# A change to a kernel

A Trainium2 kernel in Tile for eight cores. Each change is traced through the code before it is run; then its result is given, and at the end why.

## The inputs

From the reference program:

~~~python
kernel_name = 'mk_flamingo_gated_d2_seqx_r4_5221c4'
~~~

The reference program's inputs, by name, type and shape, before any split over the cores:

~~~text
x: bfloat16 [32, 128, 1024]
ctx_4096: bfloat16 [32, 128, 1024]
g_xattn: bfloat16 [2]
g_ffn: bfloat16 [2]
L0_ffn_A_w: bfloat16 [512, 1024]
L0_ffn_B_w: bfloat16 [1024, 512]
L0_ffn_Wq_w: bfloat16 [16, 1024]
L0_ffn_keys: bfloat16 [64, 16]
L1_xattn_Wq: bfloat16 [128, 128]
L1_xattn_bq: bfloat16 [128]
L1_xattn_Wk: bfloat16 [128, 128]
L1_xattn_bk: bfloat16 [128]
L1_xattn_Wv: bfloat16 [128, 128]
L1_xattn_bv: bfloat16 [128]
L1_xattn_Wo: bfloat16 [128, 128]
L1_xattn_bo: bfloat16 [128]
L1_ffn_w_gate: bfloat16 [512, 1024]
L1_ffn_s_wgate: bfloat16 [512]
L1_ffn_w_up: bfloat16 [512, 1024]
L1_ffn_s_wup: bfloat16 [512]
L1_ffn_w_down: bfloat16 [1024, 512]
L1_ffn_s_wdown: bfloat16 [1024]
L1_ffn_inv_gate: bfloat16 [1024]
L1_ffn_inv_up: bfloat16 [1024]
L1_ffn_inv_inter: bfloat16 [512]
~~~

## The kernel

This version passes the check below. Parts that the changes do not touch are left out, as marked.

~~~python
import concourse.bass as bass
import concourse.replica_groups as rg
from concourse import mybir
from concourse.libnrt import ArmIdentity, logical_to_physical_core_id
AF = mybir.ActivationFunctionType
ALU = mybir.AluOpType
AX = mybir.AxisListType
E = mybir.EngineType
bf16 = mybir.dt.bfloat16
f16 = mybir.dt.float16
f32 = mybir.dt.float32
i32 = mybir.dt.int32
AXES = ("core_a", "core_b", "hbm")
NB = 4
N = 1024
NBLK = 65
MAGIC = 1536.0
NEG = -30000.0
class Op:
    def __init__(self, eng, name, fn, args, kw):
        self.eng, self.name, self.fn, self.args, self.kw = eng, name, fn, args, kw
        aps = [a for a in args if isinstance(a, bass.AP)]
        kaps = {k: a for k, a in kw.items() if isinstance(a, bass.AP)}
        outs = [kaps.pop("out")] if "out" in kaps else [aps.pop(0)]
        if "accum_out" in kaps:
            outs.append(kaps.pop("accum_out"))
        self.outs, self.ins = outs, aps + list(kaps.values())
    def __call__(self):
        return self.fn(*self.args, **self.kw)
class Eng:
    def __init__(self, eng, real):
        self.eng, self.real = eng, real
    def __getattr__(self, name):
        fn = getattr(self.real, name)
        return lambda *a, **k: Op(self.eng, name, fn, a, k)
def _free(ap):
    n = 1
    for d in ap.shape[1:]:
        n *= d
    return n
def _cost(op):
    o, n = op.outs[0], _free(op.outs[0])
    aps = op.outs + op.ins
    big = [a for a in aps if _free(a) > 1]
    psum = any(a.space == bass.MemoryType.PSUM for a in aps)
    wide = any(a.dtype in (f32, i32) for a in big)
    if op.eng == "SP":
        return max(1160, 2 * n * o.shape[0] / 256) if op.kw.get("transpose") else 385
    if op.eng == "ACT":
        if op.name == "dma_start":
            return 385
        return 52 + 0.832 * n + (0 if op.ins[0].space == bass.MemoryType.PSUM else 43) + 93 * (len(op.ins) - 1)
    if op.eng == "POOL":
        if op.name == "tensor_tensor":
            return 505 if n == 1 else 130 + 1.9 * n
        return 20 + 0.84 * n if op.name == "memset" else 130 + 1.2 * n
    m = max(_free(a) for a in aps)
    if op.name == "reciprocal":
        return 70 + 6.3 * n
    if op.name == "memset":
        return 20 + (1.02 if wide else 0.33) * n
    if op.name in ("tensor_reduce", "bn_stats", "max", "match_replace"):
        return 64 + 1.06 * m
    if op.name == "tensor_tensor":
        return 64 + (1.05 if psum or wide else 0.53) * m
    if op.name == "scalar_tensor_tensor":
        return 64 + 1.06 * m + 61 * (len(op.ins) == 3)
    c = 64 + 61 * (op.name == "tensor_scalar" and len(op.ins) > 1)
    if psum:
        return c + (1.05 if wide else 0.53) * m
    return c + (0.53 if wide or len(op.outs) > 1 else 0.265 + 0.06 * (len(op.ins) > 2)) * m
class Stream:
    def __init__(self, gen, rank):
        self.gen, self.rank, self.head, self.last, self.ok = gen, rank, None, 0.0, 0
class Sched:
    def __init__(self, inputs):
        self.free, self.dma, self.use, self.key, self.cover, self.inputs = {}, 0.0, {}, {}, {}, inputs
        self.ring, self.scatter, self.last, self.warm, self.cols = [], set(), 0.0, None, {}
    def span(self, ap):
        t = ap.tensor
        key = self.key.get(t.name, t.name)
        if ap.space == bass.MemoryType.DRAM:
            return key, 0, 1, 0, 1
        dims = list(ap.ap)[1:]
        size = mybir.dt.size(ap.dtype)
        pitch = list(ap.ap)[0][0]
        lo = ap.offset % pitch if pitch else ap.offset
        p = ap.offset // pitch if pitch else 0
        return key, lo * size, (lo + sum(st * (n - 1) for st, n in dims) + 1) * size, p, p + ap.shape[0]
    def ready(self, op):
        t = self.ring[0] if op.name == "dma_start" and len(self.ring) == 8 else 0.0
        for aps, w in ((op.outs, True), (op.ins, False)):
            for a in aps:
                key, lo, hi, p, q = self.span(a)
                for l, h, pl, ph, end, eng, wrote in self.use.get(key, ()):
                    if l < hi and lo < h and pl < q and p < ph and (w or wrote):
                        t = max(t, end + ((60 if eng == "DVE" else 0) if eng == op.eng else 160))
        return t
    def written(self, op):
        for a in op.ins:
            if a.tensor.name not in self.inputs:
                key, lo, hi, _, _ = self.span(a)
                for l, h in sorted(self.cover.get(key, ())):
                    if l <= lo:
                        lo = max(lo, h)
                if lo < hi:
                    return False
        return True
    def known(self, st):
        while st.ok < len(st.head) and self.written(st.head[st.ok]):
            st.ok += 1
        return st.ok == len(st.head)
    def note(self, op, end):
        for aps, w in ((op.outs, True), (op.ins, False)):
            for a in aps:
                key, lo, hi, p, q = self.span(a)
                us = self.use.setdefault(key, [])
                if w:
                    self.cover.setdefault(key, set()).add((lo, hi))
                    us[:] = [u for u in us if not (lo <= u[0] and u[1] <= hi and p <= u[2] and u[3] <= q)]
                us.append((lo, hi, p, q, end, op.eng, w))
                del us[:-40]
    def pe_time(self, t, n, count=0.0):
        k = int(t / 3413.3)
        warm, streak = self.cols.get(k - 1, 0) >= 3060, self.cols.get(k - 2, 0) >= 3060
        self.cols[k] = self.cols.get(k, 0) + count
        return max(26.0, n / ((1.95 if streak else 2.4) if warm else 1.2) + 2)
    def issue(self, op, start, first=True):
        if op.eng == "PE":
            gap = start - self.free.get("PE", 0.0)
            while first and self.warm and gap > 400 and self.pe_time(self.free["PE"], 256) + 100 < gap:
                t = self.free["PE"]
                self.free["PE"] = t + self.pe_time(t, 256, 256)
                gap = start - self.free["PE"]
                self.warm()
            n = _free(op.ins[-1]) if op.name == "matmul" else 128
            c = self.pe_time(start, n, n * op.ins[0].shape[0] / 128)
        else:
            c = _cost(op)
        print('ZZ ev', op.eng, round(start), round(c), op.name, op.outs[0].tensor.name)
        op()
        self.free[op.eng] = start + c
        end = start + c
        if op.name == "dma_start":
            a = op.outs[0]
            nbytes = 2
            for d in a.shape:
                nbytes *= d
            t = nbytes / (292 if op.kw.get("transpose") else 180 if a.space == bass.MemoryType.DRAM else 340) + 20
            if self.span(a)[0] in self.scatter:
                t = 455
            self.dma = max(self.dma, start + c + 650) + t
            end = self.dma + 700
            self.ring = self.ring[-7:] + [end]
        self.note(op, end)
        self.last = start
    def spawn(self, gen):
        st = Stream(gen, self.cur.rank)
        st.last = self.last
        self.live.append(st)
        self.step(st)
    def step(self, st):
        self.cur, self.last, cur, last = st, st.last, self.cur, self.last
        try:
            h, st.ok = next(st.gen), 0
            st.head = [h] if isinstance(h, Op) else h
        except StopIteration:
            self.live.remove(st)
        self.cur, self.last = cur, last
    def run(self, streams):
        self.cur = None
        self.live = [Stream(g, k) for k, g in enumerate(streams)]
        for st in list(self.live):
            self.step(st)
        while self.live:
            best = None
            for st in sorted(self.live, key=lambda st: st.rank):
                h = st.head
                if isinstance(h, float):
                    start = h
                elif callable(h):
                    if not h():
                        continue
                    start = -1.0
                elif not self.known(st):
                    continue
                elif isinstance(h, tuple):
                    starts = [max(self.free.get(o.eng, 0.0), self.ready(o)) for o in h]
                    start, _, pick = min(zip(starts, h, range(9)), key=lambda x: x[0] + _cost(x[1]) + 200 * (x[1].eng == "DVE"))
                    st.pick = pick
                else:
                    start = max(self.free.get(h[0].eng, 0.0), self.ready(h[0]))
                if best is None or start < best[0] - 1e-6:
                    best = (start, st)
            assert best is not None, "streams wait for each other"
            st = best[1]
            if isinstance(st.head, tuple):
                st.head = [st.head[st.pick]]
            if isinstance(st.head, list):
                for op in st.head:
                    self.issue(op, max(self.free.get(op.eng, 0.0), self.ready(op)), op is st.head[0])
                st.last = self.last
            self.step(st)
def input_shard_spec():
    return {"x": (AXES, None, None), "ctx_4096": (AXES, None, None)}
def _arm_of(arm, r):
    return ArmIdentity(logical_to_physical_core_id(arm.logical - arm.logical % 8 + r, 0), n=128)
def kernel(tc, ins, outs):
    nc = tc.nc
    V, A, G, T, S = (Eng("DVE", nc.vector), Eng("ACT", nc.scalar), Eng("POOL", nc.gpsimd), Eng("PE", nc.tensor),
                     Eng("SP", nc.sync))
    sched = Sched({ap[:].tensor.name for ap in ins.values()})
    out = outs[0]
    with (
# ... lines 215 to 218 left out
        tc.tile_pool(name="dram", bufs=1, space=bass.MemoryType.DRAM) as dp,
        tc.psum_pool(name="ps", bufs=1) as pp,
    ):
        free = {kind: [f"{kind}{k}" for k in range(n)] for kind, n in (("K", 7), ("p", 4), ("f", 6), ("w", 21), ("h", 9), ("r", 20))}
        pools = {"K": pp, "w": wp, "h": wp, "r": wp}
        warm_ps = pp.tile([128, 512], f32, name="warm_ps")
        slots = []
        finites = cp.tile([128, 6, 128], f16, name="finites")
        def finite():
            yield sched.last
            yield lambda: len(free["f"]) > 0
            tag = free["f"].pop(0)
            ap = finites[:, int(tag[1]), :]
            slots.append((ap, tag))
            return ap
        def take(kind, shape, dt, name):
            yield sched.last
            yield lambda: len(free[kind]) > 0
            tag = min(free[kind], key=lambda k: max((u[4] for u in sched.use.get(k, ())), default=0.0))
            free[kind].remove(tag)
            t = pools[kind].tile(shape, dt, name=name, tag=tag)
            sched.key[t[:].tensor.name] = tag
            return t
        def bank(shape, dt, name):
            return take("K", shape, dt, name)
        def slot(shape, dt, name):
            yield sched.last
            yield lambda: len(free["p"]) > 0
            tag = free["p"].pop(0)
            k = 256 + 64 * int(tag[1])
            n = shape[1] * (shape[2] if len(shape) > 2 else 1)
            ap = warm_ps[0:shape[0], k:k + 64].bitcast(dt)[:, 0:n]
            if len(shape) > 2:
                ap = ap.rearrange("p (a b) -> p a b", b=shape[2])
            slots.append((ap, tag))
            return ap
        def work(shape, dt, name):
            return take("w", shape, dt, name)
        def half(shape, dt, name):
            return take("h", shape, dt, name)
        def row(p, dt, name, n=64):
            return take("r", [p, n], dt, name)
        def drop(*tiles):
            for t in tiles:
                k = next((k for k, (ap, _) in enumerate(slots) if ap is t), None)
                if k is not None:
                    tag = slots.pop(k)[1]
                    free[tag[0]].append(tag)
                    continue
                tag = sched.key[t[:].tensor.name]
                free[tag[0]].append(tag)
        def const(shape, dt, name):
            return cp.tile(shape, dt, name=name)
        def wT(rows, cols, name):
            return const([128, cols // 128, rows], bf16, name)
        ctxp = [rp.tile([128, 1152], bf16, name=f"ctxp{b}") for b in range(NB)]
        xs_in = [rp.tile([128, N], bf16, name=f"x{b}") for b in range(NB)]
        ctxT = {}
        wraw, WT = const([128, 4, 128], bf16, "wraw"), const([128, 4, 128], bf16, "WT")
        WkT, WvT, WqT0, WoT0 = (WT[:, k, :] for k in range(4))
# ... lines 279 to 284 left out
        prow = const([128, 2, 128], bf16, "prow")
        bk, bq, bo, gt = (const([128, n], f32, t) for t, n in (("bk", 1), ("bq", 1), ("bo", 1), ("gt", 4)))
        bvrow = const([128, 128], bf16, "bvrow")
        ivg, ivu, ivi = const([128, N], bf16, "ivg"), const([128, N], bf16, "ivu"), const([128, 512], bf16, "ivi")
        sw = {}
        keys = const([64, 16], bf16, "keys")
        keysT, MT = const([16, 64], bf16, "keysT"), const([128, 8, 64], bf16, "MT")
        WqT, WoT = const([128, 128], f16, "WqT"), const([128, 128], f16, "WoT")
        mhalf = const([128, 1], f32, "mhalf")
        kx = [rp.tile([128, NBLK, 128], f16, name=f"kx{j}") for j in range(2)]
        vx = rp.tile([128, NBLK, 128], f16, name="vx")
        vscr = [dp.tile([NBLK * 16, 128], f16, name=f"vscr{j}") for j in range(NB)]
        sched.scatter = {t[:].tensor.name for t in (*kx, vx)}
        class Fl(set):
            def add(self, x):
                print("ZZ flag", x, round(sched.last))
                set.add(self, x)
        flags = Fl()
        def has(*fs):
            return lambda: all(f in flags for f in fs)
        def load_T(t, name):
            return S.dma_start(out=t[:], in_=ins[name][:, :], transpose=True)
        def loads():
            for b in range(NB):
                ctxT[b] = yield from work([128, 8, 128], bf16, "ctxT")
                yield S.dma_start(out=ctxp[b][:, 9:9 + N], in_=ins["ctx_4096"][b])
                yield S.dma_start(out=xs_in[b][:], in_=ins["x"][b])
                yield S.dma_start(out=ctxT[b][:], in_=ins["ctx_4096"][b], transpose=True)
                flags.add(f"in{b}")
            yield load_T(AT, "L0_ffn_A_w")
            yield load_T(BT, "L0_ffn_B_w")
        def loads2():
            yield float(20000)
            yield load_T(gT, "L1_ffn_w_gate")
            yield float(26000)
            yield load_T(uT, "L1_ffn_w_up")
            yield float(32000)
            yield load_T(dT, "L1_ffn_w_down")
        def dequant():
            yield has("sw")
            for w, nm, n in ((gT, "s_wgate", 8), (uT, "s_wup", 8), (dT, "s_wdown", 4)):
                for k in range(n):
                    yield G.tensor_tensor(w[:, k, :].bitcast(f16), w[:, k, :], sw[nm][:], ALU.mult)
                drop(sw[nm])
            flags.add("dequant")
        def zero(t):
            for k in range(5):
                yield G.memset(t[:, 13 * k:13 * k + 13, :].rearrange("p a b -> p (a b)").bitcast(i32), 0)
        def masks():
            ones = yield from work([128, 1024], bf16, "ones")
            yield V.memset(ones[:].bitcast(i32), 0x3F803F80)
            yield V.memset(finites[:].rearrange("p a b -> p (a b)").bitcast(i32), 0)
            for b in range(NB):
                yield V.memset(ctxp[b][:, 0:9], 0.0)
                yield V.memset(ctxp[b][:, 9 + N:], 0.0)
            yield G.affine_select(out=idn[:], in_=ones[:, 0:128], compare_op=ALU.is_equal, fill=0.0, base=0,
                                  pattern=[[-1, 128]], channel_multiplier=1)
            yield V.tensor_copy(idh[:], idn[:])
            yield V.memset(mhalf[:], -0.5)
            yield G.affine_select(out=sel[:].rearrange("p a (h d) -> p a h d", d=16),
                                  in_=ones[:].rearrange("p (a h d) -> p a h d", a=8, h=8),
                                  compare_op=ALU.is_equal, fill=0.0, base=0,
                                  pattern=[[-8, 8], [-1, 8], [0, 16]], channel_multiplier=1)
            for t, n, pat in ((blockm, 128, [[-16, 8], [0, 16]]), (headsel, 8, [[-16, 8]])):
                yield G.affine_select(out=t[:], in_=ones[:, 0:n], compare_op=ALU.is_ge, fill=0.0, base=0,
                                      pattern=pat, channel_multiplier=1)
                yield G.affine_select(out=t[:], in_=t[:], compare_op=ALU.is_ge, fill=0.0, base=15,
                                      pattern=[[-p[0], p[1]] for p in pat], channel_multiplier=-1)
            drop(ones)
            yield from zero(kx[0])
            pi, pi2 = const([128, 1], i32, "pi"), const([128, 1], i32, "pi2")
            yield G.iota(pi[:], pattern=[[0, 1]], base=0, channel_multiplier=1)
            yield V.tensor_scalar(pi2[:], pi[:], 15, None, ALU.bitwise_and)
            pif, ri = const([128, 1], f32, "pif"), const([128, 32], i32, "ri")
            yield V.tensor_copy(pif[:], pi2[:])
            yield G.iota(ri[:], pattern=[[1, 32]], base=0, channel_multiplier=0)
            rf, m1 = const([128, 32], f32, "rf"), const([128, 32], f32, "m1")
            yield V.tensor_copy(rf[:], ri[:])
            yield V.tensor_scalar(rf[:], rf[:], pif[:, 0:1], None, ALU.subtract)
            yield V.tensor_scalar(m1[:], rf[:], 0.0, NEG, ALU.is_lt, ALU.mult)
            yield V.tensor_scalar(rf[:], rf[:], 15.5, NEG, ALU.is_gt, ALU.mult)
            m64 = const([128, 64], bf16, "m64")
            for j in range(2):
                yield V.tensor_tensor(m64[:, 32 * j:32 * j + 32], m1[:], rf[:], ALU.add)
            for par in range(2):
                yield V.tensor_copy(band[:, par, :].rearrange("p (a b) -> p a b", b=32),
                                    m64[:, 16 * par:16 * par + 32].unsqueeze(1).to_broadcast([128, 8, 32]))
            sched.warm = lambda: nc.tensor.matmul(warm_ps[:, 0:256], idn[:], band[:, 0, :], start=True, stop=True)
            yield V.memset(prow[:], 0.0)
            yield V.memset(prow[0:1, 0, 0:9], -1.0)
            yield V.memset(prow[0:1, 1, 9:128], -1.0)
            flags.add("prow")
            for t in (vx, kx[1]):
                yield from zero(t)
        def vectors():
            raw = {n: const([128, 1], bf16, n + "r") for n in ("bk", "bq", "bo", "bv")}
            graw = const([128, 4], bf16, "graw")
            yield A.dma_start(out=graw[:, 0:2], in_=ins["g_xattn"][:].partition_broadcast(128))
            yield A.dma_start(out=graw[:, 2:4], in_=ins["g_ffn"][:].partition_broadcast(128))
            yield A.activation(gt[:], graw[:], AF.Tanh)
            for k, n in enumerate(("Wk", "Wv", "Wq", "Wo")):
                yield A.dma_start(out=wraw[:, k, :], in_=ins["L1_xattn_" + n][:, :])
            W_ps = yield from bank([128, 4, 128], bf16, "W_ps")
            yield [T.transpose(W_ps[:, k, :], wraw[:, k, :], idn[:]) for k in range(4)]
            yield V.tensor_copy(WT[:], W_ps[:])
            drop(W_ps)
            for n, t in raw.items():
                yield S.dma_start(out=t[:], in_=ins["L1_xattn_" + n][:].unsqueeze(1))
            yield V.memset(bvrow[:], 0.0)
            yield S.dma_start(out=bvrow[0:1, :], in_=ins["L1_xattn_bv"][:].unsqueeze(0))
            flags.add("bvrow")
            yield S.dma_start(out=keys[:], in_=ins["L0_ffn_keys"][:, :])
            yield V.tensor_copy(bk[:], raw["bk"][:])
            yield V.tensor_scalar(bq[:], raw["bq"][:], 0.25, None, ALU.mult)
            wq16 = yield from work([16, 1024], bf16, "wq16")
            yield S.dma_start(out=wq16[:], in_=ins["L0_ffn_Wq_w"][:, :])
            kT_ps = yield from slot([16, 64], bf16, "kT_ps")
            yield T.transpose(kT_ps[:], keys[:], idn[0:64, 0:64])
            yield V.tensor_copy(keysT[:], kT_ps[:])
            drop(kT_ps)
            MT_ps = yield from bank([128, 8, 64], f32, "MT_ps")
            yield [T.matmul(MT_ps[:, k, :], wq16[:, 128 * k:128 * k + 128], keysT[:], start=True, stop=True)
                   for k in range(8)]
            yield V.tensor_copy(MT[:], MT_ps[:])
            drop(MT_ps, wq16)
            yield V.tensor_scalar(WqT[:], WqT0, 0.25, None, ALU.mult)
            yield V.tensor_scalar(WoT[:], WoT0, gt[:, 1:2], None, ALU.mult)
            wb_ps = yield from slot([128, 1], f32, "wb_ps")
            yield T.matmul(wb_ps[:], WoT0, raw["bv"][:], start=True, stop=True)
            bo0 = const([128, 1], f32, "bo0")
            yield V.tensor_copy(bo0[:], raw["bo"][:])
            yield V.scalar_tensor_tensor(bo[:], wb_ps[:], bo0[:, 0:1], gt[:, 1:2], ALU.add, ALU.mult)
            drop(wb_ps)
            yield float(14000)
            for n, k in (("s_wgate", 512), ("s_wup", 512), ("s_wdown", N)):
                sw[n] = yield from work([128, k], bf16, n)
                yield S.dma_start(out=sw[n][:], in_=ins["L1_ffn_" + n][:].partition_broadcast(128))
            flags.add("sw")
            for n, t in (("inv_gate", ivg), ("inv_up", ivu), ("inv_inter", ivi)):
                yield S.dma_start(out=t[:], in_=ins["L1_ffn_" + n][:].partition_broadcast(128))
        def small(b, name, n=1):
            return sp.tile([128, n], f32, name=f"{name}{b}")
        HALVES = [slice(0, 512), slice(512, 1024)]
        def copy(out, in_, add=0.0):
            if isinstance(add, float):
                return (A.activation(out, in_, AF.Copy, bias=add),
                        V.tensor_scalar(out, in_, add, None, ALU.add) if add else V.tensor_copy(out, in_))
            return A.activation(out, in_, AF.Identity, bias=add), V.tensor_scalar(out, in_, add, None, ALU.add)
        def ln_apply(b, xt, sums, name):
            nm32 = small(b, name + "nm32")
            yield V.tensor_scalar(nm32[:], sums[:, 0:1], sums[:, 1:2], -1.0 / (32 * N), ALU.add, ALU.mult)
            nm = small(b, name + "nm")
            yield V.tensor_scalar(nm[:], nm32[:], 32.0, None, ALU.mult)
            xn = yield from work([128, N], bf16 if name == "f1" else f16, "xn")
            var = small(b, name + "var")
            yield A.activation(xn[:], xt[:], AF.Square, bias=nm32[:, 0:1], scale=1.0 / 32.0, accum_out=var[:])
            r = yield from rstd_of(b, var[:], name)
            if name == "f1":
                yield V.tensor_scalar(xn[:], xt[:], nm[:, 0:1], r[:, 0:1], ALU.add, ALU.mult)
            else:
                nmr = small(b, name + "nmr")
                yield V.tensor_tensor(nmr[:], nm[:], r[:], ALU.mult)
                yield (A.activation(xn[:], xt[:], AF.Identity, bias=nmr[:, 0:1], scale=r[:, 0:1]),
                       V.tensor_scalar(xn[:], xt[:], nm[:, 0:1], r[:, 0:1], ALU.add, ALU.mult))
            return xn
        def rstd_of(b, var, name):
            v = small(b, name + "v")
            yield V.tensor_scalar(v[:], var, 1e-5, None, ALU.add)
            r = small(b, name + "r")
            yield G.tensor_tensor(r[:], v[:], mhalf[:], ALU.pow)
            return r
        def transpose_to(src, name, n=8):
            ps = yield from bank([128, n, 128], f16, name)
            yield [T.transpose(ps[:, k, :], src[:, 128 * k:128 * k + 128], idh[:]) for k in range(n)]
            return ps
        def transposed(src, name, n=8, add=0.0):
            ps = yield from bank([128, n, 128], f16, name + "_ps")
            t = yield from (work if n == 8 else half)([128, n, 128], f16, name)
            for j in range(0, n, n // 2):
                yield [T.transpose(ps[:, k, :], src[:, 128 * k:128 * k + 128], idh[:]) for k in range(j, j + n // 2)]
                yield copy(t[:, j:j + n // 2, :], ps[:, j:j + n // 2, :], add)
            drop(ps, src)
            return t
        def row_form(src64, name, sign=1.0):
            tp = yield from slot([128, 128], f16, "tp")
            yield T.transpose(tp[:], src64[:], idh[:])
            drop(src64)
            ts = yield from row(128, f16, name, 128)
            yield V.tensor_scalar(ts[:], tp[:], sign, None, ALU.mult)
            drop(tp)
            return ts
        def spread(dst, ts, k, **kw):
            return T.matmul(dst, sel[:, k, :], ts[:], skip_group_check=True, stop=True, **kw)
        def normalize(eslices, outs_of, name):
# ... lines 479 to 483 left out
            def outs():
                for j in range(2):
                    o_ps = yield from bank([128, 512], f32, "o_ps")
                    yield list(outs_of(j, o_ps))
                    yield copy(y[:, HALVES[j]], o_ps[:])
                    drop(o_ps)
                flags.add(flag)
# ... lines 491 to 503 left out
        kvs, kps, vs = {}, {}, {}
        def ctx_work(b):
# ... lines 506 to 523 left out
            kv = rp.tile([128, 128], f16, name=f"kvs{b}")
# ... lines 525 to 530 left out
            v_last = sp.tile([128, 128], f16, name=f"v_last{b}")
            for lo, n in ((0, 4), (4, 4), (8, 1)):
                v_ps = yield from bank([128, n, 128], f32, "v_ps")
                ops = []
                for k in range(n):
                    c = slice(128 * (lo + k), 128 * (lo + k) + 128)
                    edge = lo + k in (0, 8)
                    ops.append(T.matmul(v_ps[:, k, :], ct[:, c], WvT, start=k == 0, stop=not edge, skip_group_check=True))
                    if edge:
                        ops.append(T.matmul(v_ps[:, k, :], prow[:, lo // 8, :], bvrow[:], start=False, stop=True,
                                            skip_group_check=True))
                yield ops
                yield copy(v_sb[:, lo:lo + n, :] if lo < 8 else v_last[:].unsqueeze(1), v_ps[:])
                drop(v_ps)
            vs[b] = v_sb, v_last
            flags.add(f"v{b}")
            k_ps = []
            for j in range(2):
                k_ps.append((yield from bank([128, 512], f32, "k_ps")))
                yield T.matmul(k_ps[j][:], WkT, ct[:, 9 + 512 * j:521 + 512 * j], start=True, stop=True)
            kps[b] = ct[:, 0:NBLK * 16].bitcast(f16)
            for j in range(2):
                yield copy(kps[b][:, 9 + 512 * j:521 + 512 * j], k_ps[j][:], bk[:, 0:1])
                drop(k_ps[j])
            flags.add(f"kp{b}")
        def expand():
            for b in range(NB):
                yield has(f"kp{b}", f"scored{b - 2}") if b >= 2 else has(f"kp{b}")
                for h in range(8):
                    r = slice(16 * h, 16 * h + 16)
                    yield S.dma_start(out=kx[b % 2][r, :, r], in_=kps[b][r, :].rearrange("p (a i) -> p a i", i=16))
                flags.add(f"kx{b}")
        def store_v():
            for b in range(NB):
                yield has(f"v{b}")
                yield S.dma_start(out=vscr[b][0:1024].rearrange("(a p) c -> p a c", p=128), in_=vs[b][0][:])
                yield S.dma_start(out=vscr[b][1024:1040], in_=vs[b][1][0:16, :])
                drop(vs[b][0])
                flags.add(f"vscr{b}")
        def expand_v():
            for b in range(NB):
                yield has(f"vscr{b}", f"a1{b - 1}outs") if b else has(f"vscr{b}")
                sv = vscr[b].rearrange("(b i) c -> i b c", i=16)
                for h in range(8):
                    r = slice(16 * h, 16 * h + 16)
                    yield S.dma_start(out=vx[r, :, r], in_=sv[:, :, r])
                flags.add(f"vx{b}")
        def l0_attn(b, res):
            xt = xs_in[b]
            st = small(b, "st", 12)
# ... lines 581 to 600 left out
            yield has(f"kvs{b}")
            def outs_of(j, o_ps):
                yield T.matmul(o_ps[:], kvs[b][:], eq[:, HALVES[j]], start=True, stop=True)
            y = yield from normalize(lambda k: [eq[:, 128 * k:128 * k + 128]], outs_of, f"l0{b}")
# ... lines 605 to 611 left out
        def l0_ffn(b, res, sums):
# ... lines 613 to 634 left out
            gs = small(b, "gs")
            yield V.scalar_tensor_tensor(gate[:], rep[:], -1e38, sc[:], ALU.is_lt, ALU.mult, accum_out=gs[:])
            drop(sc, rep)
            zg = yield from half([128, 512], f16, "zg")
            yield V.tensor_tensor(zg[:].rearrange("p (e r) -> p e r", r=8), z_ps[:].rearrange("p (e r) -> p e r", r=8),
                                  gate[:].unsqueeze(2).to_broadcast([128, 64, 8]), ALU.mult)
            drop(z_ps, gate)
            gr = small(b, "gr")
            yield V.reciprocal(gr[:], gs[:])
            gr2 = small(b, "gr2")
            yield V.tensor_scalar(gr2[:], gr[:], gt[:, 2:3], 2.0, ALU.mult, ALU.mult)
            zt = yield from transposed(zg, "zt", 4)
            s2 = small(b, "x2s", 2)
            for j in range(2):
                o_ps = yield from bank([128, 512], f32, "f0o_ps")
                yield [T.matmul(o_ps[:], zt[:, k, :], BT[:, k, HALVES[j]], start=k == 0, stop=k == 3) for k in range(4)]
                yield V.scalar_tensor_tensor(res[:, HALVES[j]], o_ps[:], gr2[:, 0:1], res[:, HALVES[j]], ALU.mult, ALU.add,
                                             accum_out=s2[:, j:j + 1])
                drop(o_ps)
            drop(zt)
            return s2
        pieces = [[] for _ in range(4)]
        for i in range(NBLK):
            t0, t1 = max(0, 16 * (i - 1)), min(N, 16 * (i + 1))
            while t0 < t1:
                e = min(t1, (t0 // 256 + 1) * 256)
                pieces[t0 // 256].append((i, 1 - i % 2, t0 % 256, e - t0))
                t0 = e
        wide = set()
        def l1_attn(b, res, sums):
            xn = yield from ln_apply(b, res, sums, "a1")
            q = yield from work([128, N], f16, "q")
            for j in range(2):
                q_ps = yield from bank([128, 512], f32, "q_ps")
                yield T.matmul(q_ps[:], WqT[:], xn[:, HALVES[j]], start=True, stop=True)
                yield copy(q[:, HALVES[j]], q_ps[:], bq[:, 0:1])
                drop(q_ps)
            drop(xn)
            yield has(f"kx{b}")
            es = {}
            def exps(j):
                yield lambda: len(wide) < 2
                wide.add((b, j))
                sm = yield from half([128, 2, 256], f16, "sm")
                quarters = []
                for i in range(2):
                    qd = 2 * j + i
                    s_ps = yield from bank([128, 2, 256], f32, "sc_ps")
                    quarters.append(s_ps)
                    yield [T.matmul(s_ps[:].rearrange("p a b -> p (a b)"), idh[:], band[:].rearrange("p a b -> p (a b)"),
                                    start=True, stop=False, skip_group_check=True)] + [
                        T.matmul(s_ps[:, par, o:o + n], kx[b % 2][:, kb, :], q[:, 256 * qd + o:256 * qd + o + n],
                                 start=False, stop=True, skip_group_check=True) for kb, par, o, n in pieces[qd]]
                    s0 = yield from half([128, 256], f16, "s0")
                    yield copy(s0[:], s_ps[:, 0, :])
                    yield V.tensor_tensor(sm[:, i, :], s0[:], s_ps[:, 1, :], ALU.max)
                    drop(s0)
                tp = yield from transpose_to(sm[:].rearrange("p a b -> p (a b)"), "a1T", 4)
                drop(sm)
                mx = yield from finite()
                yield V.tensor_reduce(mx[:, 32 * j:32 * j + 32], tp[:].rearrange("p k (h d) -> p (k h) d", d=16), AX.X,
                                      ALU.max)
                drop(tp)
                ts = yield from row_form(mx, "a1ts", -1.0)
                e = yield from work([128, 2, 2, 256], f16, "e")
                for i, s_ps in enumerate(quarters):
                    yield [spread(s_ps[:, par, 128 * k:128 * k + 128], ts, 4 * j + 2 * i + k, start=False)
                           for par in range(2) for k in range(2)]
                    yield A.activation(e[:, i, :, :], s_ps[:], AF.Exp)
# ... lines 704 to 713 left out
            yield has(f"vx{b}")
            def outs_of(j, o_ps):
                first = True
                for par in range(2):
                    for qd in (2 * j, 2 * j + 1):
                        for i, p, o, n in pieces[qd]:
                            if p == par:
                                c = 256 * (qd % 2) + o
                                yield T.matmul(o_ps[:, c:c + n], vx[:, i, :], es[j][:, qd % 2, par, o:o + n], start=first,
                                               stop=True, skip_group_check=True)
                                first = False
            def eslices(k):
                return [es[k // 4][:, (k // 2) % 2, par, 128 * (k % 2):128 * (k % 2) + 128] for par in range(2)]
            y = yield from normalize(eslices, outs_of, f"a1{b}")
            drop(es[0], es[1])
            flags.add(f"av{b}")
            s3 = small(b, "x3s", 2)
            for j in range(2):
                w_ps = yield from bank([128, 512], f32, "w_ps")
                yield T.matmul(w_ps[:], WoT[:], y[:, HALVES[j]], start=True, stop=True)
                yield V.scalar_tensor_tensor(res[:, HALVES[j]], w_ps[:], bo[:, 0:1], res[:, HALVES[j]], ALU.add, ALU.add,
                                             accum_out=s3[:, j:j + 1])
                drop(w_ps)
            drop(y)
            return s3
        def quant(b, xs, name, n):
            am = small(b, name + "am")
            yield V.tensor_reduce(am[:], xs[:], AX.X, ALU.max, apply_absolute_value=True)
            s = small(b, name + "s")
            yield V.tensor_scalar(s[:], am[:], 1.0 / 127.0, 1e-8, ALU.mult, ALU.max)
            r = small(b, name + "r")
            yield V.reciprocal(r[:], s[:])
            yield V.tensor_scalar(xs[:], xs[:], r[:, 0:1], MAGIC, ALU.mult, ALU.add)
            qt = yield from transposed(xs, name + "T", n, -MAGIC)
            return s, qt
        def l1_ffn(b, res, sums):
            xn = yield from ln_apply(b, res, sums, "f1")
            yield has("dequant")
            up = {}
            def up_branch():
                xu = yield from work([128, N], f16, "xu")
                yield G.tensor_tensor(xu[:], xn[:], ivu[:], ALU.mult), V.tensor_tensor(xu[:], xn[:], ivu[:], ALU.mult)
                flags.add(f"xu{b}")
                s, qt = yield from quant(b, xu, "qu", 8)
                accu = yield from bank([128, 512], f32, "accu")
                for j in (0, 4):
                    yield [T.matmul(accu[:], qt[:, k, :], uT[:, k, :].bitcast(f16), start=k == 0, stop=k == 7)
                           for k in range(j, j + 4)]
                drop(qt)
                up["s"], up["acc"] = s, accu
                flags.add(f"up{b}")
            sched.spawn(up_branch())
            xg = yield from work([128, N], f16, "xg")
            yield G.tensor_tensor(xg[:], xn[:], ivg[:], ALU.mult), V.tensor_tensor(xg[:], xn[:], ivg[:], ALU.mult)
            sg, qt = yield from quant(b, xg, "qg", 8)
            accg = yield from bank([128, 512], f32, "accg")
            yield [T.matmul(accg[:], qt[:, k, :], gT[:, k, :].bitcast(f16), start=k == 0, stop=k == 7) for k in range(4)]
            yield [T.matmul(accg[:], qt[:, k, :], gT[:, k, :].bitcast(f16), start=k == 0, stop=k == 7) for k in range(4, 8)]
            drop(qt)
            hs = small(b, "hs")
            yield V.tensor_scalar(hs[:], sg[:], 0.5, None, ALU.mult)
            th = yield from work([128, 512], f32, "th")
            yield A.activation(th[:], accg[:], AF.Tanh, scale=hs[:, 0:1])
            yield V.scalar_tensor_tensor(th[:], th[:], 1.0, accg[:], ALU.add, ALU.mult)
            drop(accg)
            yield has(f"up{b}", f"xu{b}")
            drop(xn)
            hsu = small(b, "hsu")
            yield V.tensor_tensor(hsu[:], hs[:], up["s"][:], ALU.mult)
            it = yield from half([128, 512], bf16, "it")
            yield V.scalar_tensor_tensor(it[:], up["acc"][:], hsu[:, 0:1], th[:], ALU.mult, ALU.mult)
            drop(up["acc"], th)
            yield V.tensor_scalar(it[:], it[:], 10.0, -10.0, ALU.min, ALU.max)
            xi = yield from half([128, 512], f16, "xi")
            yield V.tensor_tensor(xi[:], it[:], ivi[:], ALU.mult)
            drop(it)
            si, qt = yield from quant(b, xi, "qi", 4)
            sig = small(b, "sig")
            yield V.tensor_tensor(sig[:], si[:], gt[:, 3:4], ALU.mult)
            x4 = x4s[b] = xs_in[b]
            for j in range(2):
                o_ps = yield from bank([128, 512], f32, "f1o_ps")
                yield [T.matmul(o_ps[:], qt[:, k, :], dT[:, k, HALVES[j]].bitcast(f16), start=k == 0, stop=k == 3)
                       for k in range(4)]
                yield V.scalar_tensor_tensor(x4[:, HALVES[j]], o_ps[:], sig[:, 0:1], res[:, HALVES[j]], ALU.mult, ALU.add)
                drop(o_ps)
                done[f"{b}{j}"] = sched.last + 800
                flags.add(f"done{b}{j}")
            drop(qt)
        x4s, done = {}, {}
        def main(b):
            yield has(f"in{b}")
            res = rp.tile([128, N], f32, name=f"res{b}")
            sched.spawn(ctx_work(b))
            s1 = yield from l0_attn(b, res)
            sched.cur.rank += 2
            s2 = yield from l0_ffn(b, res, s1)
            sched.cur.rank += 2
            s3 = yield from l1_attn(b, res, s2)
            sched.cur.rank += 2
            yield from l1_ffn(b, res, s3)
        parts = [(b, slice(0, N)) for b in range(NB - 1)] + [(NB - 1, h) for h in HALVES]
        every = [dp.tile([8, 128, h.stop - h.start], bf16, name=f"every{k}") for k, (_, h) in enumerate(parts)]
        outv = out.rearrange("(r b) c n -> b r c n", b=NB)
        def arms(engines):
            for arm in tc.SwitchCoreId(engines, n=128):
                yield arm.logical % 8 == 0, arm, _arm_of(arm, 0)
        def gather(done):
            yield has("done00")
            with tc.collective(replica_groups=[list(range(8))], shared_outs=[e[:] for e in every], sems=len(parts)) as cc:
# ... lines 824 to 845 left out
                for t in todo:
                    store(cc, *t)
        def store(cc, k, key):
            b, h = parts[k]
            for root, arm, dst in arms([E.Pool, E.SP]):
                if root:
                    tot = sum(bin(rg.get_dma_mask_from_physical(int(_arm_of(arm, r)), int(arm))).count("1")
                              for r in range(1, 8))
                    cc.wait_inc(cc.sems[k], tot, acquire=[every[k][:]])
                    nc.sync.dma_start(out=outv[b, 1:8, :, h], in_=every[k][1:8])
            sched.dma = max(sched.dma, sched.last) + 5600
            sched.free["POOL"] = max(sched.free["POOL"], sched.last) + 600
# ... lines 858 to 861 left out
~~~

## The check

Each version is built for the chip and then run in the instruction-level simulator with its race detector on. The run must end, and the outputs must be finite and agree with the reference within bounds. A version can fail by a data race, a semaphore race, a deadlock, NaN or inf, wrong values, a read of memory that it has not written, or a refusal by the build. The simulator fills memory that was never written with NaN and refuses most reads of bytes that still belong to an earlier tile. Tile gives a tile its slot at its first write; tiles of one tag take their slots in the order in which the code first writes them, while other ready work may be reordered; a deadlock over slots is found when the kernel is built.

## Change 1, to the kernel above

~~~diff
--- before.py
+++ after.py
@@ -25,6 +25,7 @@
         if "accum_out" in kaps:
             outs.append(kaps.pop("accum_out"))
         self.outs, self.ins = outs, aps + list(kaps.values())
+        self.then = None
     def __call__(self):
         return self.fn(*self.args, **self.kw)
 class Eng:
@@ -71,7 +72,7 @@
     return c + (0.53 if wide or len(op.outs) > 1 else 0.265 + 0.06 * (len(op.ins) > 2)) * m
 class Stream:
     def __init__(self, gen, rank):
-        self.gen, self.rank, self.head, self.last, self.ok = gen, rank, None, 0.0, 0
+        self.gen, self.rank, self.head, self.last, self.ok, self.pick = gen, rank, None, 0.0, 0, None
 class Sched:
     def __init__(self, inputs):
         self.free, self.dma, self.use, self.key, self.cover, self.inputs = {}, 0.0, {}, {}, {}, inputs
@@ -106,6 +107,11 @@
                 if lo < hi:
                     return False
         return True
+    def finish(self, start, op):
+        end = start + _cost(op) + 100 * (op.eng == "DVE")
+        if op.then:
+            end = max(end + 160, self.free.get(op.then[0], 0.0)) + op.then[1]
+        return end
     def known(self, st):
         while st.ok < len(st.head) and self.written(st.head[st.ok]):
             st.ok += 1
@@ -162,7 +168,8 @@
     def step(self, st):
         self.cur, self.last, cur, last = st, st.last, self.cur, self.last
         try:
-            h, st.ok = next(st.gen), 0
+            h, st.ok = st.gen.send(st.pick), 0
+            st.pick = None
             st.head = [h] if isinstance(h, Op) else h
         except StopIteration:
             self.live.remove(st)
@@ -186,8 +193,7 @@
                     continue
                 elif isinstance(h, tuple):
                     starts = [max(self.free.get(o.eng, 0.0), self.ready(o)) for o in h]
-                    start, _, pick = min(zip(starts, h, range(9)), key=lambda x: x[0] + _cost(x[1]) + 200 * (x[1].eng == "DVE"))
-                    st.pick = pick
+                    start, _, st.pick = min(zip(starts, h, range(9)), key=lambda x: self.finish(*x[:2]))
                 else:
                     start = max(self.free.get(h[0].eng, 0.0), self.ready(h[0]))
                 if best is None or start < best[0] - 1e-6:
@@ -291,10 +297,10 @@
         keysT, MT = const([16, 64], bf16, "keysT"), const([128, 8, 64], bf16, "MT")
         WqT, WoT = const([128, 128], f16, "WqT"), const([128, 128], f16, "WoT")
         mhalf = const([128, 1], f32, "mhalf")
-        kx = [rp.tile([128, NBLK, 128], f16, name=f"kx{j}") for j in range(2)]
+        kx = [rp.tile([128, 8, NBLK * 16], f16, name=f"kx{j}") for j in range(2)]
         vx = rp.tile([128, NBLK, 128], f16, name="vx")
         vscr = [dp.tile([NBLK * 16, 128], f16, name=f"vscr{j}") for j in range(NB)]
-        sched.scatter = {t[:].tensor.name for t in (*kx, vx)}
+        sched.scatter = {t[:].tensor.name for t in (vx,)}
         class Fl(set):
             def add(self, x):
                 print("ZZ flag", x, round(sched.last))
@@ -328,8 +334,9 @@
                 drop(sw[nm])
             flags.add("dequant")
         def zero(t):
-            for k in range(5):
-                yield G.memset(t[:, 13 * k:13 * k + 13, :].rearrange("p a b -> p (a b)").bitcast(i32), 0)
+            z = t[:].rearrange("p a b -> p (a b)").bitcast(i32)
+            for k in range(0, 4160, 832):
+                yield G.memset(z[:, k:k + 832], 0)
         def masks():
             ones = yield from work([128, 1024], bf16, "ones")
             yield V.memset(ones[:].bitcast(i32), 0x3F803F80)
@@ -439,14 +446,31 @@
             var = small(b, name + "var")
             yield A.activation(xn[:], xt[:], AF.Square, bias=nm32[:, 0:1], scale=1.0 / 32.0, accum_out=var[:])
             r = yield from rstd_of(b, var[:], name)
-            if name == "f1":
-                yield V.tensor_scalar(xn[:], xt[:], nm[:, 0:1], r[:, 0:1], ALU.add, ALU.mult)
+            nmr = small(b, name + "nmr")
+            yield V.tensor_tensor(nmr[:], nm[:], r[:], ALU.mult)
+            yield (A.activation(xn[:], xt[:], AF.Identity, bias=nmr[:, 0:1], scale=r[:, 0:1]),
+                   V.tensor_scalar(xn[:], xt[:], nm[:, 0:1], r[:, 0:1], ALU.add, ALU.mult))
+            return xn
+        def add_res(out, ps, scale, bias, res, sums=None, old=None):
+            if scale is None:
+                ways = [V.scalar_tensor_tensor(out, ps, bias, res, ALU.add, ALU.add, accum_out=sums)]
+            elif sums is None:
+                ways = [V.scalar_tensor_tensor(out, ps, scale, res, ALU.mult, ALU.add)]
             else:
-                nmr = small(b, name + "nmr")
-                yield V.tensor_tensor(nmr[:], nm[:], r[:], ALU.mult)
-                yield (A.activation(xn[:], xt[:], AF.Identity, bias=nmr[:, 0:1], scale=r[:, 0:1]),
-                       V.tensor_scalar(xn[:], xt[:], nm[:, 0:1], r[:, 0:1], ALU.add, ALU.mult))
-            return xn
+                ways = [V.scalar_tensor_tensor(out, ps, scale, res, ALU.mult, ALU.add, accum_out=sums)]
+            if len(free["w"]) > 1:
+                t = yield from work([128, 512], f32, "addend")
+                kw = {} if sums is None else {"accum_out": sums}
+                act = A.activation(t[:], ps, AF.Copy, scale=scale, **kw) if scale is not None else A.activation(
+                    t[:], ps, AF.Identity, bias=bias, **kw)
+                act.then = "POOL", 1100
+                if (yield (ways[0], act)):
+                    if sums is not None:
+                        yield V.tensor_tensor(sums, sums, old, ALU.add)
+                    yield G.tensor_tensor(out, t[:], res, ALU.add)
+                drop(t)
+            else:
+                yield ways[0]
         def rstd_of(b, var, name):
             v = small(b, name + "v")
             yield V.tensor_scalar(v[:], var, 1e-5, None, ALU.add)
@@ -558,7 +582,7 @@
                 yield has(f"kp{b}", f"scored{b - 2}") if b >= 2 else has(f"kp{b}")
                 for h in range(8):
                     r = slice(16 * h, 16 * h + 16)
-                    yield S.dma_start(out=kx[b % 2][r, :, r], in_=kps[b][r, :].rearrange("p (a i) -> p a i", i=16))
+                    yield S.dma_start(out=kx[b % 2][r, h, :], in_=kps[b][r, :])
                 flags.add(f"kx{b}")
         def store_v():
             for b in range(NB):
@@ -648,8 +672,8 @@
             for j in range(2):
                 o_ps = yield from bank([128, 512], f32, "f0o_ps")
                 yield [T.matmul(o_ps[:], zt[:, k, :], BT[:, k, HALVES[j]], start=k == 0, stop=k == 3) for k in range(4)]
-                yield V.scalar_tensor_tensor(res[:, HALVES[j]], o_ps[:], gr2[:, 0:1], res[:, HALVES[j]], ALU.mult, ALU.add,
-                                             accum_out=s2[:, j:j + 1])
+                yield from add_res(res[:, HALVES[j]], o_ps[:], gr2[:, 0:1], None, res[:, HALVES[j]], s2[:, j:j + 1],
+                                   sums[:, j:j + 1])
                 drop(o_ps)
             drop(zt)
             return s2
@@ -683,7 +707,7 @@
                     quarters.append(s_ps)
                     yield [T.matmul(s_ps[:].rearrange("p a b -> p (a b)"), idh[:], band[:].rearrange("p a b -> p (a b)"),
                                     start=True, stop=False, skip_group_check=True)] + [
-                        T.matmul(s_ps[:, par, o:o + n], kx[b % 2][:, kb, :], q[:, 256 * qd + o:256 * qd + o + n],
+                        T.matmul(s_ps[:, par, o:o + n], kx[b % 2][:, :, 16 * kb:16 * kb + 16], q[:, 256 * qd + o:256 * qd + o + n],
                                  start=False, stop=True, skip_group_check=True) for kb, par, o, n in pieces[qd]]
                     s0 = yield from half([128, 256], f16, "s0")
                     yield copy(s0[:], s_ps[:, 0, :])
@@ -731,8 +755,8 @@
             for j in range(2):
                 w_ps = yield from bank([128, 512], f32, "w_ps")
                 yield T.matmul(w_ps[:], WoT[:], y[:, HALVES[j]], start=True, stop=True)
-                yield V.scalar_tensor_tensor(res[:, HALVES[j]], w_ps[:], bo[:, 0:1], res[:, HALVES[j]], ALU.add, ALU.add,
-                                             accum_out=s3[:, j:j + 1])
+                yield from add_res(res[:, HALVES[j]], w_ps[:], None, bo[:, 0:1], res[:, HALVES[j]], s3[:, j:j + 1],
+                                   sums[:, j:j + 1])
                 drop(w_ps)
             drop(y)
             return s3
@@ -743,7 +767,8 @@
             yield V.tensor_scalar(s[:], am[:], 1.0 / 127.0, 1e-8, ALU.mult, ALU.max)
             r = small(b, name + "r")
             yield V.reciprocal(r[:], s[:])
-            yield V.tensor_scalar(xs[:], xs[:], r[:, 0:1], MAGIC, ALU.mult, ALU.add)
+            yield (A.activation(xs[:], xs[:], AF.Copy, bias=MAGIC, scale=r[:, 0:1]),
+                   V.tensor_scalar(xs[:], xs[:], r[:, 0:1], MAGIC, ALU.mult, ALU.add))
             qt = yield from transposed(xs, name + "T", n, -MAGIC)
             return s, qt
         def l1_ffn(b, res, sums):
@@ -795,7 +820,7 @@
                 o_ps = yield from bank([128, 512], f32, "f1o_ps")
                 yield [T.matmul(o_ps[:], qt[:, k, :], dT[:, k, HALVES[j]].bitcast(f16), start=k == 0, stop=k == 3)
                        for k in range(4)]
-                yield V.scalar_tensor_tensor(x4[:, HALVES[j]], o_ps[:], sig[:, 0:1], res[:, HALVES[j]], ALU.mult, ALU.add)
+                yield from add_res(x4[:, HALVES[j]], o_ps[:], sig[:, 0:1], None, res[:, HALVES[j]])
                 drop(o_ps)
                 done[f"{b}{j}"] = sched.last + 800
                 flags.add(f"done{b}{j}")
~~~

### Trace

1. Hunks, in order.
 - `Op` gains `self.then = None`, and `Stream` gains `pick`.
 - `finish` scores alternatives. `step` uses `st.gen.send(st.pick)` and then clears the pick.
 - `kx` goes from [128, 65, 128] to [128, 8, 1040] f16, and `scatter` keeps only `vx`.
 - `zero` clears a flat i32 view in five pieces.
 - `ln_apply` gives "f1" the ACT/DVE choice too.
 - `add_res` is new: a "w" slot, an ACT op, a Pool add and a fix of the sums.
 - `expand` writes `kx[b % 2][r, h, :]`, and the score matmul reads `kx[b % 2][:, :, 16 * kb:16 * kb + 16]`.
 - Three residual adds call `add_res`, and `quant` gets an ACT alternative.

2. The send protocol. Does a pick reach the wrong yield? A fresh stream has `pick` None, so the first `send(None)` is legal. For a tuple head, `run` sets `st.pick` in the scan, replaces the head by `[st.head[st.pick]]`, issues it, and `step` sends the index. `yield from` passes it down to `if (yield (ways[0], act))`: 0 means DVE, 1 means ACT. After the send, `st.pick = None`, so later list, float and callable heads send None. A stream scanned but not chosen keeps its tuple head and is scored again before it is used. A spawned stream has its own `pick`. The line `st.pick = None` closes this.

3. `finish(*x[:2])` receives (start, op). For `act`, `then` is ("POOL", 1100), and `self.free.get("POOL", 0.0)` exists as a float lookup. Other ops have None. Only choice and emission order change; Tile builds the semaphores from what is emitted.

4. `zero`. 65*128 = 8320 and 8*1040 = 8320 f16 elements, which is 4160 i32. `range(0, 4160, 832)` gives 0, 832, 1664, 2496 and 3328; the last piece ends at 4160. Both `vx` and `kx` are covered fully. Each tile still takes 16640 bytes per partition, so space is unchanged.

5. `kx` contents. For h=0, r is 0:16 and the DMA writes partitions 0-15, elements 0..1039. For h=3, partitions 48-63, elements 3120..4159. For h=7, partitions 112-127, elements 7280..8319. Source and destination are both [16, 1040], and partitions sit in dim 0 on both sides. Stationary column 16h+i is `kx[:, h, 16kb+i]`; the old one was `kx[:, kb, 16h+i]`, filled from `kps[..., 16a+i]`. The same value arrives: partition p is nonzero only for h = p//16. For kb=64 the slice is 1024:1040, inside the row of 1040. Source columns 0..8 and 1033..1039 are the zero pads of `ctxp`, from `V.memset(ctxp[b][:, 0:9], 0.0)` and `ctxp[b][:, 9 + N:]`.

6. Is a [128, 8, 16] stationary operand legal? Its dims are the partition dim, then [1040, 8] and [1, 16], 128 columns in all, each later dim inside the tensor's row. The Trainium skill's SBUF page describes operands as a start address with step/count pairs, up to a 4-D layout, with partitions from dim 0; this fits, and 1040 fits a 16-bit step. Whether the builder's matmul takes a three-dimensional `lhsT` outside DoubleRow is not printed. This remains a small refusal risk.

7. Can a `kx[1]` DMA be emitted before its zeroing? `expand` for b=1 waits on `kp1` only, and neither version has a flag for the zeroing. Program order comes from modelled start times. The memsets of `kx[1]` come last in `masks`, while `kp1` needs the transfers of in1 and the context work. The new DMA is modelled cheaper (33280/340 + 20 = 118 against 455), so the ring of eight blocks less; the issue cost stays 385 each, and `kp1` still precedes. An early DMA followed by a memset would wipe keys. Parts of `ctx_work` are left out, so no exact time can be formed; the change moves this margin little for b=1. It stays open as a low risk.

8. Reuse for b=2: `scored0` precedes the rewrite, and the rewrite touches only the diagonal blocks; Tile orders it behind the matmul reads. The zero blocks are never overwritten.

9. `add_res`, the sums. The DVE path gives the row sum of the new half. The ACT path gives sum(scale*ps), or sum(ps + bias), in `sums`, then `V.tensor_tensor(sums, sums, old, ALU.add)` adds the old half's sum. Sum(new) = sum(addend) + sum(old), if `old` column j is the sum of half j. For `l1_attn`, `old` is `s2`, written per `HALVES[j]`. For `l0_ffn`, `old` is the sums returned by `l0_attn`, whose writer is left out. `ln_apply` adds columns 0 and 1 and divides by N, so the two together are the whole row; the split by half is not visible. If both halves take ACT, the total is right under any split.

10. Does `res` change before `old` is used? `old` is a separate small tile, not recomputed. The Pool add `G.tensor_tensor(out, t[:], res, ALU.add)` reads `res` and writes it elementwise at the same addresses. Its operands are SBUF only, so the PSUM ban on Pool is respected; ACT alone reads `ps`. For `x4` the output is bf16 in `xs_in[b]` from f32 inputs, as the DVE form wrote it.

11. Slot of `t`. [128, 512] f32 is 2048 bytes, equal to [128, 1024] f16, so the "w" tag size does not grow. If DVE is picked, `t` is dropped unwritten; a slot is given at the first write, so it holds nothing. If ACT is picked, the Pool read is emitted before `drop(t)`. `drop(o_ps)` follows the ACT read in emission.

12. Can the wait for `t` deadlock? The check `len(free["w"]) > 1` precedes `work`, but `take` yields before popping, so others may empty the list. The stream then waits holding a bank. With 21 slots and most holders able to finish, a full cycle needs both "w" and "K" exhausted; a remote possibility.

13. Activation operands. `AF.Copy` with `scale` as a [128, 1] AP and an immediate bias: the ScalarE page allows scale and bias as immediates or pointers. `Identity` takes the bias AP `bo[:, 0:1]`, as `copy` does. In `quant`, ACT gives fma(xs, r, 1536) rounded to f16; between 1024 and 2048 the f16 spacing is 1, so the integer rounding trick holds, one rounding fewer than DVE. In-place elementwise is safe.

14. "f1": `nmr` = nm*r is written before the tuple; Identity gives x*r + nm*r, equal to (x+nm)*r. Four extra [128, 1] tiles with distinct names are negligible.

15. Weighing. No certain fault was found. The riskiest new access is the strided stationary read of `kx`; its values are closed by `kx[b % 2][r, h, :]` with the full zeroing. Residual risks are builder acceptance of that shape, the unseen half split of `l0_attn`'s sums, and emission order against the zeroing. The forecast is a pass.

Verdict before the run: it passes the check (chance of passing: 79 in 100).

### Result

The version was refused by the build.

~~~text
AssertionError: matmul: the stationary operand (lhsT) lowers to [[8320, 128], [1040, 8], [1, 16]], which must be a [K, M] pattern with exactly one free dimension (got 3 dims including the partition dim); slice or rearrange lhsT so its free dims merge (the compiler back end: "RHS AP can only have one free dimension")
~~~

## Trying a fix

Step 6 left builder acceptance open, and that is the fault. The message's [8320, 128] is the 8 * 1040 partition row of the new `kx`; [1040, 8] and [1, 16] come from `kx[b % 2][:, :, 16 * kb:16 * kb + 16]`. After 16 elements the next head starts 1040 on, so the two free dims cannot merge. The matmul needs the 128 columns at one step. Key runs longer than 16 that are contiguous per head, written by `kx[b % 2][r, h, :]`, exclude that while column 16h+i must feed output partition 16h+i. The repair puts the 65 blocks outermost again, as in `vx`, with the matching DMA, matmul slice and scatter cost entry. The flat `zero` fits both layouts and stays, as do `add_res`, `finish` and the ACT alternatives. The other printed `lhsT` operands have one free dimension.

~~~diff
--- before.py
+++ after.py
@@ -298,8 +298,8 @@
         WqT, WoT = const([128, 128], f16, "WqT"), const([128, 128], f16, "WoT")
         mhalf = const([128, 1], f32, "mhalf")
-        kx = [rp.tile([128, 8, NBLK * 16], f16, name=f"kx{j}") for j in range(2)]
+        kx = [rp.tile([128, NBLK, 128], f16, name=f"kx{j}") for j in range(2)]
         vx = rp.tile([128, NBLK, 128], f16, name="vx")
         vscr = [dp.tile([NBLK * 16, 128], f16, name=f"vscr{j}") for j in range(NB)]
-        sched.scatter = {t[:].tensor.name for t in (vx,)}
+        sched.scatter = {t[:].tensor.name for t in (*kx, vx)}
         class Fl(set):
             def add(self, x):
@@ -583,5 +583,5 @@
                 for h in range(8):
                     r = slice(16 * h, 16 * h + 16)
-                    yield S.dma_start(out=kx[b % 2][r, h, :], in_=kps[b][r, :])
+                    yield S.dma_start(out=kx[b % 2][r, :, r], in_=kps[b][r, :].rearrange("p (a i) -> p a i", i=16))
                 flags.add(f"kx{b}")
         def store_v():
@@ -708,5 +708,5 @@
                     yield [T.matmul(s_ps[:].rearrange("p a b -> p (a b)"), idh[:], band[:].rearrange("p a b -> p (a b)"),
                                     start=True, stop=False, skip_group_check=True)] + [
-                        T.matmul(s_ps[:, par, o:o + n], kx[b % 2][:, :, 16 * kb:16 * kb + 16], q[:, 256 * qd + o:256 * qd + o + n],
+                        T.matmul(s_ps[:, par, o:o + n], kx[b % 2][:, kb, :], q[:, 256 * qd + o:256 * qd + o + n],
                                  start=False, stop=True, skip_group_check=True) for kb, par, o, n in pieces[qd]]
                     s0 = yield from half([128, 256], f16, "s0")
~~~

`kx[b % 2][:, kb, :]` is [8320, 128], [1, 128]: one free dimension, with the key values of the passing kernel. The tile keeps 16640 bytes per partition, and five pieces of 832 i32 still clear all 4160. No new allocation is added. What remains are risks the refusal may have hidden: `AF.Copy` with pointer scale and bias 1536, the half split of `l0_attn`'s sums, and a slot wait in `add_res`. A pass is likelier. Chance of passing: 80 in 100.

The patched version passed the check.

The run confirms that the patched slice builds and that the check passes; the version was not run on a chip. The patch cures the fault for the check but gives up the long contiguous `kx` transfers. The try says that longer key runs "exclude that", the single step. This holds only for keys in natural order: two blocks interleaved in `kps` allow runs of 32, read at step 2, and all 65 interleaved allow the full run of 1040, read at step 65, since 1040 is 16 * 65. The kept parts were tested together, not one by one.

## Why change 1 failed

The rule that decides comes from the message: `lhsT` must be a [K, M] pattern with exactly one free dimension. Two free dims merge only if the outer step equals the inner step times the inner count, which here would be 16. Before the change, `kx[b % 2][:, kb, :]` on the `[128, NBLK, 128]` tile gave 128 columns at step 1, and that protected the score matmul.

On a chip. The build refuses this version, so no program exists and nothing reaches a chip.

The trace in hindsight. Step 6 reached the place, wrote the right steps and counts, and then let it go: "This remains a small refusal risk." It took the SBUF page's general "4-D layout" as evidence that three dims fit. That layout describes an operand's encoding; it does not say that a matmul's stationary operand may use all of it.

The printed evidence pointed the other way. The matmul calls shown, among them `zt[:, k, :]`, `vx[:, i, :]`, `sel[:, k, :]` and `WkT`, pass a stationary operand with one free dim. The Trainium skill's TensorE page gives weights one step between columns for fast weight load and names a 3D pattern only for DoubleRow. None of this proves a refusal, but with it the refusal deserved much more weight. Step 15 repeated the underweighting: it named this read the riskiest access, but closed only its values, listed builder acceptance as a mere residual risk and forecast a pass.

Step 7's open concern about zeroing `kx[1]` is not the fault: in the patched version `expand` still waits only on `kp1` for b=1, and it passed.

To carry over. When a tile's layout is changed to make a DMA contiguous, write out the [step, count] list of every matmul stationary slice of it and check that, outside DoubleRow, the free dims merge into one. An operand encoding that allows more dims does not show that the matmul builder accepts them.
